# A change to a kernel

A Trainium2 kernel in raw Bass. Each change is traced through the code before it is run; then its result is given, and at the end why.

## The inputs

From the reference program:

~~~python
kernel_name = 'mk_gnn_preln_d2_gnn_r8_8e4a7e'
_drawn_inputs = setup_inputs
def setup_inputs(seed: int=0):
    np.random.seed(seed)
    _w = jnp.asarray
    def _rec_inputs():
        import jax
        import jax.numpy as jnp
        _gk = jax.random.key(seed)
        x = -0.0002117 + 1 * jax.random.normal(jax.random.fold_in(_gk, 1), (3125, 1024), jnp.float32)
        src = jax.random.randint(jax.random.fold_in(_gk, 2), (50000,), 0, 3125, jnp.int32)
        dst = jax.random.randint(jax.random.fold_in(_gk, 3), (50000,), 0, 3125, jnp.int32)
        _o = jnp.argsort(dst, stable=True)
        src = src[_o]
        dst = dst[_o]
        return (x, src, dst)
    x, src, dst = _rec_inputs()
    def _L0_gnn_setup():
        import jax, jax.numpy as jnp
        import numpy as np
        N = 3125
        E = 50000
        H = 4
        C = 256
        D_IN = 1024
        NEG_SLOPE = 0.2
        key = jax.random.key(seed)
        k1, k2, k3, k4, k5, k6 = jax.random.split(key, 6)
        x = jax.random.normal(k1, (N, D_IN), dtype=jnp.float32)
        edge_index = jax.random.randint(k2, (2, E), 0, N, dtype=jnp.int64)
        scale = 1.0 / np.sqrt(D_IN)
        W = jax.random.normal(k3, (D_IN, H * C), dtype=jnp.float32) * scale
        att_src = jax.random.normal(k4, (H, C), dtype=jnp.float32) * 0.1
        att_dst = jax.random.normal(k5, (H, C), dtype=jnp.float32) * 0.1
        bias = jax.random.normal(k6, (H * C,), dtype=jnp.float32) * 0.01
        return {'x': x, 'edge_index': edge_index, 'W': W, 'att_src': att_src, 'att_dst': att_dst, 'bias': bias}
    _L0_gnn_all = _L0_gnn_setup()
    _L0_gnn_in = {k: v for k, v in _L0_gnn_all.items() if k in ('W', 'att_src', 'att_dst', 'bias')}
    del _L0_gnn_all
    def _L1_gnn_setup():
        import jax, jax.numpy as jnp
        import numpy as np
        NEG_SLOPE = 0.1
        EPS = 1e-05
        key = jax.random.key(seed)
        k1, k2, k3, k4, k5 = jax.random.split(key, 5)
        N, E, DIN, DOUT = (1250, 20000, 1024, 1024)
        x = jax.random.normal(k1, (N, DIN), dtype=jnp.float32)
        W = jax.random.normal(k2, (DIN, DOUT), dtype=jnp.float32) * 0.02
        a = jax.random.normal(k3, (1, 2 * DOUT), dtype=jnp.float32) * 0.02
        src = jax.random.randint(k4, (E,), 0, N, dtype=jnp.int64)
        dst = jax.random.randint(k5, (E,), 0, N, dtype=jnp.int64)
        return {'x': x, 'W': W, 'a': a, 'src': src, 'dst': dst}
    _L1_gnn_all = _L1_gnn_setup()
    _L1_gnn_in = {k: v for k, v in _L1_gnn_all.items() if k in ('W', 'a')}
    del _L1_gnn_all
    return {'x': x, 'src': src, 'dst': dst, 'L0_gnn_W': _L0_gnn_in['W'], 'L0_gnn_att_src': _L0_gnn_in['att_src'], 'L0_gnn_att_dst': _L0_gnn_in['att_dst'], 'L0_gnn_bias': _L0_gnn_in['bias'], 'L1_gnn_W': _L1_gnn_in['W'], 'L1_gnn_a': _L1_gnn_in['a']}
def setup_inputs(seed=0):
    import zlib
    import numpy as np
    out = dict(_drawn_inputs(seed))
    spreads = {}
    factors = {'L0_gnn_bias': 7.729, 'L1_gnn_a': 4.539}
    for name, (base, spread) in spreads.items():
        noise = np.random.default_rng([zlib.crc32(name.encode()), seed]).standard_normal(out[name].shape)
        drawn = base * np.exp(spread * noise) if base else spread * noise
        out[name] = jnp.asarray(drawn.astype(out[name].dtype))
    for name, factor in factors.items():
        out[name] = (out[name] * factor).astype(out[name].dtype)
    return out
~~~

## The kernel

This version passes the check below. Parts that the changes do not touch are left out, as marked.

~~~python
from contextlib import ExitStack
import concourse.bass as bass
from concourse import mybir
F32 = mybir.dt.float32
F32R = mybir.dt.float32r
BF16 = mybir.dt.bfloat16
F16 = mybir.dt.float16
U32 = mybir.dt.uint32
I32 = mybir.dt.int32
ALU = mybir.AluOpType
ACT = mybir.ActivationFunctionType
AX_X = mybir.AxisListType.X
P = 128
N = 3125
D = 1024
H = 4
C = D // H
E = 50000
SLOPE0 = 0.2
SLOPE1 = 0.1
LN_EPS = 1e-5
SUM_EPS = 1e-5
NEG = -1.0e30
TILES = -(-N // P)
NP = TILES * P
TAIL = N - (TILES - 1) * P
KC = D // P
HALF = 512
CX = C + 1
GT = 5
G = TILES // GT
GW = GT * P
EP = 125
ER = E // EP
# ... lines 35 to 42 stand in the diff
def hold(eng, passed, sem, value):
    eng.wait_ge(sem, value)
    eng.sem_inc(passed, 1)
def build(nc, x, src, dst, w0, att_src, att_dst, bias, w1, a1, out):
    counts = nc.dram_tensor("counts", [NP * NP, 1], F32, kind="Internal").ap()
    table = nc.dram_tensor("edge_table", [NP * NP, 1], F32, kind="Internal").ap()
    table2 = table.rearrange("(d s) o -> d (s o)", s=NP)
    arow_d = nc.dram_tensor("a_src_rows", [H * TILES, P], F32, kind="Internal").ap()
    trow_d = nc.dram_tensor("dst_term_rows", [G * 2 * H * GT, P], F32, kind="Internal").ap()
    agg_d = nc.dram_tensor("attention_sums", [H, NP, CX], F32, kind="Internal").ap()
    x1_d = nc.dram_tensor("x1", [NP, D], F32, kind="Internal").ap()
    alrow_d = nc.dram_tensor("al_rows", [TILES, P], F32, kind="Internal").ap()
    low_d = nc.dram_tensor("h2_low", [NP, D], F32R, kind="Internal").ap()
    ctx = ExitStack()
    with ctx:
        ident = ctx.enter_context(nc.sbuf_tensor("ident", [P, P], F32))
        crowded = ctx.enter_context(nc.sbuf_tensor("crowded", [P, 1], I32))
        with ExitStack() as both:
            xp = both.enter_context(nc.sbuf_tensor("xp", [P, TILES, H, CX], F32))
            a_src = both.enter_context(nc.sbuf_tensor("a_src", [P, TILES * H], F32))
            a_dst = both.enter_context(nc.sbuf_tensor("a_dst", [P, TILES * H], F32))
            with ExitStack() as edges:
                key = edges.enter_context(nc.sbuf_tensor("key", [P, EX], F32))
                phase1(nc, x, src, dst, w0, att_src, att_dst, table, table2, arow_d,
                       ident, xp, a_src, a_dst, key, crowded)
                any_edges(nc, table, counts, ident, key, crowded)
            phase2(nc, table2, arow_d, trow_d, agg_d, ident, xp, a_src, a_dst)
        with ExitStack() as both:
            h2 = both.enter_context(nc.sbuf_tensor("h2", [P, TILES * D], F32R))
            al = both.enter_context(nc.sbuf_tensor("al", [P, TILES], F32))
            ar = both.enter_context(nc.sbuf_tensor("ar", [P, TILES], F32))
            phase3(nc, x, bias, w1, a1, agg_d, x1_d, alrow_d, low_d, ident, h2, al, ar)
            phase4(nc, table2, alrow_d, x1_d, low_d, ident, h2, ar, out)
def phase1(nc, x, src, dst, w0, att_src, att_dst, table, table2, arow_d,
           ident, xp, a_src, a_dst, key, crowded):
    ctx = ExitStack()
    with ctx:
        def sb(name, shape, dt=F32):
            return ctx.enter_context(nc.sbuf_tensor(name, shape, dt))
        def sem(name):
            return ctx.enter_context(nc.semaphore(name))
        w_sb = sb("w0_sb", [P, KC, D])
        att_bc = sb("att_bc", [P, 2, D])
        xt = [sb(f"xt{k}", [P, D]) for k in range(2)]
        ht = [sb(f"ht{k}", [P, D]) for k in range(2)]
        hT = [sb(f"hT{k}", [P, KC, P]) for k in range(2)]
        stats = sb("stats", [P, 2, 6])
        mv = sb("mv", [P, 2])
        std = sb("std", [P, 1])
        rstd = sb("rstd", [P, 1])
        nbias = sb("nbias", [P, 1])
        prod = sb("prod", [P, C])
        asd = [sb(f"asd{k}", [P, 2, H]) for k in range(2)]
        a_hm = sb("a_hm", [P, H * TILES])
        a_rows = sb("a_rows", [H * TILES, P])
        neg = sb("neg", [P, 1, GW])
        e_src = sb("e_src", [P, EX], I32)
        e_dst = sb("e_dst", [P, EX], I32)
        equal = [sb(f"equal{k}", [P, HALO + ER], BF16) for k in range(2)]
        later = sb("later", [P, ER], BF16)
        before = sb("before", [P, ER], BF16)
        back = sb("back", [P, 2, ER])
        bad = sb("bad", [P, 1])
        bad_all = sb("bad_all", [P, 1])
        lnc = sb("lnc", [P, ER])
        skip = sb("skip", [P, ER])
        idx = sb("idx", [P, ER], U32)
        idx_st = [sb(f"idx_st{k}", [P, EB], U32) for k in range(2)]
        lnc_st = [sb(f"lnc_st{k}", [P, EB]) for k in range(2)]
        eps = sb("eps", [P, 1])
        tp = ctx.enter_context(nc.psum_tensor("tp", [P, KC * P], F32))
        mm = [ctx.enter_context(nc.psum_tensor(f"mm{k}", [P, D], F32)) for k in range(2)]
        edges_in = sem("edges_in")
        weights_in = sem("weights_in")
        x_in = [sem(f"x_in{k}") for k in range(2)]
        neg_set = sem("neg_set")
        ones_set = sem("ones_set")
        table_clear = sem("table_clear")
        consts = sem("consts")
        stats_done = sem("stats_done")
        aggr_done = sem("aggr_done")
        std_done = sem("std_done")
        rstd_done = sem("rstd_done")
        norm_done = sem("norm_done")
        h_done = sem("h_done")
        h_used = sem("h_used")
        hT_done = sem("hT_done")
        mm_done = sem("mm_done")
        xp_copied = sem("xp_copied")
        scored = sem("scored")
        scores_kept = sem("scores_kept")
        a_hm_done = sem("a_hm_done")
        a_T_done = sem("a_T_done")
        a_rows_done = sem("a_rows_done")
        a_rows_out = sem("a_rows_out")
        pads_set = sem("pads_set")
        key_done = sem("key_done")
        compared = sem("compared")
        tallied = sem("tallied")
        edge_math = sem("edge_math")
        bad_set = sem("bad_set")
        bad_done = sem("bad_done")
        bad_summed = sem("bad_summed")
        ln_in = sem("ln_in")
        ln_done = sem("ln_done")
        idx_done = sem("idx_done")
        staged = sem("staged")
        lnc_out = [sem(f"lnc_out{k}") for k in range(2)]
        passed = sem("passed_phase1")
        block = ctx.enter_context(nc.Block())
        @block.sync
        def _(sp):
            sp.sem_inc(h_done, 2)
            sp.wait_ge(pads_set, 2)
            for e_sb, e_in in ((e_dst, dst), (e_src, src)):
                near = e_in.rearrange("(p t) -> p t", t=ER)
                sp.dma_start(e_sb[0:EP, HALO:HALO + ER], near).then_inc(edges_in, 16)
                sp.dma_start(e_sb[1:EP, 0:HALO], near[0:EP - 1, ER - HALO:ER]).then_inc(edges_in, 16)
                sp.dma_start(e_sb[0:EP - 1, HALO + ER:EX], near[1:EP, 0:HALO]).then_inc(edges_in, 16)
# ... lines 162 to 167 stand in the diff
            for k, att in enumerate((att_src, att_dst)):
                sp.dma_start(att_bc[:, k, :],
                             att.rearrange("h c -> (h c)").rearrange("(o n) -> o n", o=1).to_broadcast([P, D]))\
                    .then_inc(weights_in, 16)
            with sp.Fori(1, TILES // 2) as r:
                i = r * 2
                for k in range(2):
                    load(i + k, k)
            load(TILES - 1, 0, TAIL)
            sp.wait_ge(a_rows_done, 1)
            sp.dma_start(arow_d, a_rows[:, :]).then_inc(a_rows_out, 16)
            sp.wait_ge(a_rows_out, 16)
        @block.gpsimd
        def _(pool):
            pool.memset(neg[:, :, :], NEG).then_inc(neg_set, 1)
            pool.memset(ident[:, :], 0.0).then_inc(consts, 1)
            pool.wait_ge(consts, 1)
            pool.affine_select(out=ident[:, :], in_=ident[:, :], compare_op=ALU.not_equal, fill=1.0,
                               base=0, pattern=[[-1, P]], channel_multiplier=1).then_inc(consts, 1)
            pool.wait_ge(bad_done, 1)
            pool.partition_all_reduce(bad_all[:, :], bad[:, :], P, bass.bass_isa.ReduceOp.add)\
                .then_inc(bad_summed, 1)
            pool.wait_ge(table_clear, 16 * TILES)
            pool.wait_ge(idx_done, 1)
            pool.wait_ge(ln_done, 2)
            def write_counts(b, k):
                cols = bass.ds(b * EB, EB)
                pool.tensor_copy(idx_st[k][:, :], idx[:, cols]).then_inc(staged, 1)
                pool.tensor_copy(lnc_st[k][:, :], lnc[:, cols]).then_inc(staged, 1)
                hold(pool, passed, staged, 2 * b + 2)
                for j in range(EB):
                    pool.indirect_dma_start(
                        out=table, out_offset=bass.IndirectOffsetOnAxis(ap=idx_st[k][:, j:j + 1], axis=0),
                        in_=lnc_st[k][:, j:j + 1], in_offset=None,
                        bounds_check=NP * NP - 1, oob_is_err=False).then_inc(lnc_out[k], 16)
            blocks = ER // EB
            for k in range(2):
                write_counts(k, k)
            with pool.Fori(1, blocks // 2) as r:
                b = r * 2
                for k in range(2):
                    hold(pool, passed, lnc_out[k], b * (8 * EB))
                    write_counts(b + k, k)
            for k in range(2):
                pool.wait_ge(lnc_out[k], ER * 8)
        @block.scalar
        def _(act):
            def normalise(i, k):
                act.wait_ge(aggr_done, i + 1)
                act.activation(std[:, :], mv[:, 1:2], ACT.Sqrt, bias=eps[:, :]).then_inc(std_done, 1)
                act.wait_ge(norm_done, i + 1)
                act.wait_ge(h_used, i + 1)
                act.activation(ht[k][:, :], xt[k][:, :], ACT.Relu, bias=nbias[:, :], scale=rstd[:, :])\
                    .then_inc(h_done, 1)
            def keep_transposed(i, k):
                act.wait_ge(h_used, i + 3)
                act.wait_ge(mm_done, i + 1)
                act.activation(hT[k][:, :, :].rearrange("p k n -> p (k n)"), tp[:, :], ACT.Copy)\
                    .then_inc(hT_done, 1)
            def keep_xp(i, k):
# ... lines 228 to 251 stand in the diff
                    keep_transposed(i + k + 1, 1 - k)
                    normalise(i + k + 2, k)
                    keep_xp(i + k, k)
            keep_transposed(TILES - 2, 1)
            normalise(TILES - 1, 0)
            keep_xp(TILES - 3, 0)
            keep_transposed(TILES - 1, 0)
            keep_xp(TILES - 2, 1)
            keep_xp(TILES - 1, 0)
            act.wait_ge(a_T_done, 1)
            act.activation(a_rows[:, :], tp[0:H * TILES, 0:P], ACT.Copy).then_inc(a_rows_done, 1)
        @block.vector
        def _(dve):
            dve.memset(e_dst[:, :], -1).then_inc(pads_set, 1)
            dve.memset(e_src[:, :], -1).then_inc(pads_set, 1)
            dve.memset(later[:, :], 0.0).then_inc(tallied, 1)
            dve.memset(before[:, :], 0.0).then_inc(tallied, 1)
            dve.memset(xp[:, :, :, C:CX], 1.0).then_inc(ones_set, 1)
            dve.memset(eps[:, :], LN_EPS).then_inc(ones_set, 1)
            def statistics(i, k, rounds):
                dve.wait_ge(x_in[k], rounds * 16)
                for j in range(2):
                    dve.bn_stats(stats[:, j, :], xt[k][:, j * HALF:(j + 1) * HALF]).then_inc(stats_done, 1)
                hold(dve, passed, stats_done, 2 * i + 2)
                dve.bn_aggr(mv[:, :], stats[:, :, :].rearrange("p a b -> p (a b)")).then_inc(aggr_done, 1)
                dve.wait_ge(std_done, i + 1)
                dve.reciprocal(rstd[:, :], std[:, :]).then_inc(rstd_done, 1)
                dve.wait_ge(rstd_done, i + 1)
                dve.scalar_tensor_tensor(out=nbias[:, :], in0=mv[:, 0:1], scalar=-1.0, in1=rstd[:, :],
                                         op0=ALU.mult, op1=ALU.mult).then_inc(norm_done, 1)
                dve.wait_ge(h_done, i + 3)
            def score(i, k):
                dve.wait_ge(mm_done, i + 3)
                for h in range(H):
                    for j in range(2):
                        dve.tensor_tensor_reduce(out=prod[:, :], in0=mm[k][:, h * C:(h + 1) * C],
                                                 in1=att_bc[:, j, h * C:(h + 1) * C], scale=1.0, scalar=0.0,
                                                 op0=ALU.mult, op1=ALU.add, accum_out=asd[k][:, j, h:h + 1])\
                            .then_inc(scored, 1)
                        dve.wait_ge(scored, i * (2 * H) + 2 * h + j + 1)
                dve.tensor_copy(a_src[:, bass.ds(i * H, H)], asd[k][:, 0, :]).then_inc(scores_kept, 1)
                dve.tensor_copy(a_dst[:, bass.ds(i * H, H)], asd[k][:, 1, :]).then_inc(scores_kept, 1)
            mine = slice(HALO, HALO + ER)
            def compare(k, slot):
                dve.tensor_tensor(equal[slot][:, :], key[:, 0:HALO + ER], key[:, bass.ds(k, HALO + ER)],
                                  ALU.is_equal).then_inc(compared, 1)
            def tally(k, slot):
                dve.wait_ge(compared, k)
                dve.wait_ge(tallied, k * 2)
                dve.tensor_tensor(later[:, :], later[:, :], equal[slot][:, mine], ALU.add).then_inc(tallied, 1)
                dve.tensor_tensor(before[:, :], before[:, :], equal[slot][:, bass.ds(k * -1 + HALO, ER)],
                                  ALU.add).then_inc(tallied, 1)
            def two_comparisons(r):
                k = r * 2 + 1
                for j in range(2):
                    dve.wait_ge(tallied, (k + j) * 2)
                    compare(k + j + 1, 1 - j)
                    tally(k + j, j)
            def index_edges():
                dve.tensor_tensor(back[:, 0, :], e_dst[:, mine], e_dst[:, HALO - 1:HALO + ER - 1],
                                  ALU.subtract).then_inc(edge_math, 1)
                dve.tensor_tensor(back[:, 1, :], e_dst[:, mine], e_dst[:, 0:ER],
                                  ALU.subtract).then_inc(edge_math, 1)
                dve.wait_ge(edge_math, 2)
                dve.tensor_scalar(back[:, 0, :], back[:, 0, :], 0.0, None, ALU.is_lt).then_inc(edge_math, 1)
                dve.tensor_scalar(back[:, 1, :], back[:, 1, :], 1.0, None, ALU.is_lt).then_inc(edge_math, 1)
                dve.wait_ge(edge_math, 4)
                dve.tensor_reduce(bad[0:EP, :], back[0:EP, :, :].rearrange("p a b -> p (a b)"), AX_X, ALU.max)\
                    .then_inc(bad_done, 1)
                dve.wait_ge(bad_done, 1)
                dve.wait_ge(tallied, 2 * HALO)
                dve.tensor_scalar(lnc[:, :], later[:, :], 1.0, None, ALU.add).then_inc(ln_in, 1)
                dve.tensor_scalar(back[:, 0, :], key[:, mine], 0.0, None, ALU.is_lt).then_inc(edge_math, 1)
                dve.wait_ge(edge_math, 5)
                dve.tensor_tensor(back[:, 0, :], back[:, 0, :], before[:, :], ALU.add).then_inc(edge_math, 1)
                dve.wait_ge(bad_summed, 1)
                dve.wait_ge(edge_math, 6)
                dve.tensor_scalar(back[:, 0, :], back[:, 0, :], bad_all[:, :], None, ALU.add)\
                    .then_inc(edge_math, 1)
                dve.tensor_copy(crowded[:, :], bad_all[:, :]).then_inc(edge_math, 1)
                dve.wait_ge(edge_math, 8)
                dve.tensor_scalar(skip[:, :], back[:, 0, :], 0.0, OOB, ALU.is_gt, ALU.mult)\
                    .then_inc(edge_math, 1)
                dve.wait_ge(edge_math, 9)
                dve.tensor_tensor(idx[:, :], skip[:, :], key[:, mine], ALU.add).then_inc(idx_done, 1)
                dve.wait_ge(ln_done, 1)
                dve.scalar_tensor_tensor(out=lnc[:, :], in0=later[:, :], scalar=0.5, in1=lnc[:, :],
                                         op0=ALU.is_gt, op1=ALU.mult).then_inc(ln_done, 1)
            dve.memset(bad[:, :], 0.0).then_inc(bad_set, 1)
            dve.wait_ge(bad_set, 1)
            dve.wait_ge(edges_in, 96)
            dve.scalar_tensor_tensor(out=key[:, :], in0=e_dst[:, :], scalar=float(NP), in1=e_src[:, :],
# ... lines 344 to 356 stand in the diff
                    statistics(r * 2 + k + 2, k, r + 2)
                    score(r * 2 + k, k)
            statistics(TILES - 1, 0, TILES // 2 + 1)
            score(TILES - 3, 0)
            score(TILES - 2, 1)
            score(TILES - 1, 0)
            dve.wait_ge(scores_kept, 2 * TILES)
            dve.tensor_copy(a_hm[:, :].rearrange("p (h t) -> p h t", h=H),
                            a_src[:, :].rearrange("p (t h) -> p h t", h=H)).then_inc(a_hm_done, 1)
        @block.tensor
        def _(pe):
            def transpose_h(i, k):
                pe.wait_ge(h_done, i + 3)
                pe.wait_ge(hT_done, i)
                for c in range(KC):
                    last = pe.transpose(tp[:, c * P:(c + 1) * P], ht[k][:, c * P:(c + 1) * P], ident[:, :])
                last.then_inc(h_used, 1)
            def project(i, k):
                pe.wait_ge(hT_done, i + 1)
                pe.wait_ge(xp_copied, i + 1)
                for c in range(KC):
                    for f in range(2):
                        last = pe.matmul(mm[k][:, f * HALF:(f + 1) * HALF], hT[k][:, c, :],
                                         w_sb[:, c, f * HALF:(f + 1) * HALF], start=c == 0, stop=c == KC - 1)
                last.then_inc(mm_done, 1)
            pe.sem_inc(xp_copied, 2)
            pe.wait_ge(consts, 2)
            pe.wait_ge(weights_in, 48)
            transpose_h(0, 0)
            with pe.Fori(0, TILES // 2) as r:
                i = r * 2
                for k in range(2):
                    transpose_h(i + k + 1, 1 - k)
                    project(i + k, k)
            project(TILES - 1, 0)
            pe.wait_ge(a_hm_done, 1)
            pe.wait_ge(hT_done, TILES)
            pe.transpose(tp[0:H * TILES, 0:P], a_hm[:, :], ident[:, :]).then_inc(a_T_done, 1)
def any_edges(nc, table, counts, ident, key, crowded):
    with ExitStack() as ctx:
        flag = nc.values_load(crowded[0:1, 0:1], min_val=0, max_val=P)
        ctx.enter_context(nc.If(flag > 0))
        ctx.enter_context(ExitStack())
        def sb(name, shape, dt=F32):
            return ctx.enter_context(nc.sbuf_tensor(name, shape, dt))
        def sem(name):
            return ctx.enter_context(nc.semaphore(name))
        zeros = sb("zeros", [P, NP])
        below = sb("below", [P, P])
        col = sb("col", [P, 1])
        spread = sb("spread", [P, P])
        same = sb("same", [P, P])
        same_low = sb("same_low", [P, P])
        times = sb("times", [P, 1])
        first = sb("first", [P, 1])
        skip1 = sb("skip1", [P, 1])
        idx1 = sb("idx1", [P, 1], U32)
        seen = sb("seen", [P, 1])
        ln_seen = sb("ln_seen", [P, 1])
        turned = ctx.enter_context(nc.psum_tensor("turned", [P, P], F32))
        set_up = sem("set_up")
        zeroed = sem("zeroed")
        col_math = sem("col_math")
        turned_done = sem("turned_done")
        idx_ready = sem("idx_ready")
        seen_clear = sem("seen_clear")
        seen_in = sem("seen_in")
        seen_done = sem("seen_done")
        ln_seen_done = sem("ln_seen_done")
        written = sem("written")
        col_written = sem("col_written")
        passed = sem("passed_any_edges")
        block = ctx.enter_context(nc.Block())
        @block.sync
        def _(sp):
            sp.wait_ge(set_up, 1)
            with sp.Fori(0, TILES) as i:
                sp.dma_start(rows(counts.rearrange("(d s) o -> d (s o)", s=NP), i), zeros[:, :])\
                    .then_inc(zeroed, 16)
        @block.gpsimd
        def _(pool):
# ... lines 438 to 444 left out
            with pool.Fori(0, ER) as c:
# ... lines 446 to 459 left out
        def _(act):
            with act.Fori(0, ER) as c:
                act.wait_ge(seen_done, c + 1)
                act.activation(ln_seen[:, :], seen[:, :], ACT.Ln).then_inc(ln_seen_done, 1)
        @block.tensor
        def _(pe):
            with pe.Fori(0, ER) as c:
# ... lines 467 to 469 left out
        def _(dve):
            dve.wait_ge(set_up, 3)
            with dve.Fori(0, ER) as c:
# ... lines 473 to 475 left out
                step(1, dve.tensor_copy(col[:, :], key[:, bass.ds(c + HALO, 1)]))
                step(2, dve.tensor_copy(spread[:, :], col[:, :].to_broadcast([P, P])))
# ... lines 478 to 489 left out
def phase2(nc, table2, arow_d, trow_d, agg_d, ident, xp, a_src, a_dst):
# ... lines 491 to 502 left out
    assert VS >= H and CW <= GW and CH * CW == NP and ITEMS % 2 == 0 and STEPS % VS == 0 and COPY < STEPS - 1
# ... lines 504 to 509 left out
    with ctx:
        def sb(name, shape, dt=F32):
            return ctx.enter_context(nc.sbuf_tensor(name, shape, dt))
        def sem(name):
            return ctx.enter_context(nc.semaphore(name))
# ... lines 515 to 517 left out
        L = sb("L", [P, TILES, GW])
        t12 = [sb(f"t12_{k}", [P, 2, GW]) for k in range(2)]
        v = [sb(f"v{k}", [P, GW]) for k in range(VS)]
# ... lines 521 to 563 left out
        def _(sp):
            def load_item(g, item, first=False):
                c, dt = divmod(item, GT)
                if dt == 0 and first:
                    if c >= 2:
                        hold(sp, passed, maxed, (item - GT) * H + H)
                    for h in range(H):
                        sp.dma_start(a_src_chunk(c, h, first),
                                     arow_v[h:h + 1, c * CW:(c + 1) * CW].to_broadcast([P, CW])).then_inc(bc2_in[c % 2], 16)
                elif dt == 0:
                    hold(sp, passed, maxed, (g * ITEMS + item) * H + H)
                    sp.dma_start(bc[:, :, :], arow_v[:, c * CW:(c + 1) * CW].rearrange("(o h) c -> o h c", o=1)
                                 .to_broadcast([P, H, CW])).then_inc(bc_in, 16)
                hold(sp, passed, maxed, (g * ITEMS + item) * H)
                sp.dma_start(nat[item % 2][:, :], table2[bass.ds(g * GW + dt * P, P), c * CW:(c + 1) * CW])\
                    .then_inc(nat_in[item % 2], 16)
            def store_sums(g, h):
                unit = g * H + h
                hold(sp, passed, acc_free, unit * GT + 2 * GT)
                sp.dma_start(agg_d[h, bass.ds(g * GW, GW), :].rearrange("(t p) c -> p t c", p=P),
                             stage[:, :, :]).then_inc(agg_out, 16)
            def load_terms(g, h, first=False):
# ... lines 586 to 588 left out
                sp.dma_start(t12[h % 2][:, :, :],
                               rows_g.rearrange("(k h t) p -> h k (t p)", k=2, h=H)[h:h + 1, :, :]
                               .to_broadcast([P, 2, GW])).then_inc(t12_in[h % 2], 16)
# ... lines 592 to 616 left out
            with sp.Fori(1, G - 1) as g:
                group(g, True)
            group(G - 1, False)
            store_sums(G - 1, H - 1)
            sp.wait_ge(agg_out, 16 * G * H + 16)
        @block.gpsimd
        def _(pool):
            def load_block(g, s):
                hold(pool, passed, L_turned, g * TILES + max(s + 1, 2))
                pool.dma_start(blk[s % 2][:, :, :],
                               table2[bass.ds(g * GW, GW), s * P:(s + 1) * P].rearrange("(t p) c -> p t c", p=P))\
                    .then_inc(blk_in[s % 2], 16)
            pool.sem_inc(L_turned, 2)
            with pool.Fori(0, G) as g:
# ... lines 631 to 633 left out
        def _(act):
# ... lines 635 to 639 left out
            def fill(g, s):
                act.wait_ge(L_turned, g * TILES + s + 3)
                act.activation(L[:, s, :], lt[:, 0:GW], ACT.Copy).then_inc(L_filled, 1)
# ... lines 643 to 661 left out
            with act.Fori(0, G - 1) as g:
                group(g, True)
            group(G - 1, False)
        @block.tensor
        def _(pe):
# ... lines 667 to 700 left out
            with pe.Fori(0, G - 1) as g:
                group(g, True)
            group(G - 1, False)
        @block.vector
        def _(dve):
# ... lines 706 to 795 left out
            with dve.Fori(1, G - 1) as g:
                group(g, True)
            group(G - 1, False)
            keep_sums(G - 1, H - 1)
def phase3(nc, x, bias, w1, a1, agg_d, x1_d, alrow_d, low_d, ident, h2, al, ar):
    HC = KC // 2
    ctx = ExitStack()
    with ctx:
        def sb(name, shape, dt=F32):
            return ctx.enter_context(nc.sbuf_tensor(name, shape, dt))
        def sem(name):
            return ctx.enter_context(nc.semaphore(name))
# ... lines 808 to 834 left out
        x_in = [sem(f"xb_in{k}") for k in range(2)]
# ... lines 836 to 862 left out
        def _(sp):
            def load_x(i, k, rounds, size=P):
                hold(sp, passed, h_done, i + 1)
                hold(sp, passed, x1_out[k], rounds * 16)
                sp.dma_start(xt[k][0:size, :], rows(x, i, size)).then_inc(x_in[k], 16)
# ... lines 868 to 871 left out
            def store(i, k):
                hold(sp, passed, x1_done, i + 1)
                sp.dma_start(rows(x1_d, i), xt[k][:, :]).then_inc(x1_out[k], 16)
# ... lines 875 to 881 left out
            sp.dma_start(bias_bc[:, :], bias.rearrange("(o n) -> o n", o=1).to_broadcast([P, D]))\
# ... lines 883 to 890 left out
            sp.dma_start(a_bc[:, :, :].rearrange("p k n -> p (k n)"), a1.to_broadcast([P, 2 * D])).then_inc(a_in, 16)
            with sp.Fori(0, TILES // 2 - 1) as r:
# ... lines 893 to 907 left out
        def _(pool):
            with pool.Fori(0, TILES) as i:
                hold(pool, passed, low_done, i + 3)
                pool.dma_start(rows(low_d, i), low[:, :]).then_inc(low_out, 16)
            pool.wait_ge(low_out, 16 * TILES)
        @block.scalar
        def _(act):
# ... lines 915 to 938 left out
            with act.Fori(0, TILES // 2 - 1) as r:
# ... lines 940 to 956 left out
        def _(dve):
            def finish_layer(i, k, rounds):
# ... lines 959 to 966 left out
                dve.wait_ge(x_in[k], rounds * 16)
# ... lines 968 to 1030 left out
            with dve.Fori(1, TILES // 2 - 1) as r:
# ... lines 1032 to 1039 left out
        def _(pe):
# ... lines 1041 to 1062 left out
            with pe.Fori(0, TILES // 2) as r:
# ... lines 1064 to 1072 left out
def phase4(nc, table2, alrow_d, x1_d, low_d, ident, h2, ar, out):
# ... lines 1074 to 1081 left out
    with ctx:
        def sb(name, shape, dt=F32):
            return ctx.enter_context(nc.sbuf_tensor(name, shape, dt))
        def sem(name):
            return ctx.enter_context(nc.semaphore(name))
# ... lines 1087 to 1090 left out
        w = [sb(f"w{k}", [P, GW]) for k in range(WS)]
        w_high = [sb(f"w_high{k}", [P, GW], F32R) for k in range(WS)]
        w_low = [sb(f"w_low{k}", [P, GW], F32R) for k in range(WS)]
        h2_low = [sb(f"h2_low{k}", [P, HALF], F32R) for k in range(WS)]
        raw = [sb(f"raw{k}", [P, GW]) for k in range(2)]
        w_sum = sb("w_sum", [P, GW])
# ... lines 1097 to 1131 left out
        def _(sp):
            def load_L(g, n):
# ... lines 1134 to 1137 left out
                sp.dma_start(w[n % WS][:, :], table2[dt * P:(dt + 1) * P, bass.ds(g * GW, GW)])\
                    .then_inc(L_in[n % WS], 16)
            def load_x1(g, f, last=False):
                hold(sp, passed, y_out, (g * 2 + f) * 16 + (32 if last and f == 1 else 16))
                sp.dma_start(y[:, :, :], x1_d[bass.ds(g * GW, GW), f * HALF:(f + 1) * HALF]
                             .rearrange("(t p) c -> p t c", p=P)).then_inc(x1_in, 16)
            def store(g, f, last=False):
# ... lines 1145 to 1147 left out
                sp.dma_start(out[bass.ds(g * GW, whole * P), cols].rearrange("(t p) c -> p t c", p=P),
# ... lines 1149 to 1164 left out
            sp.dma_start(neg_al[:, :], alrow_d.rearrange("t p -> (t p)").rearrange("(o n) -> o n", o=1)
                         .to_broadcast([P, NP])).then_inc(al_in, 16)
            group(0, first=True)
            with sp.Fori(1, G - 1) as g:
                group(g)
            group(G - 1, last=True)
            store(G - 1, 1, last=True)
            sp.wait_ge(y_out, 16 + 16 * (2 * G + 2))
        @block.gpsimd
        def _(pool):
            with pool.Fori(0, G) as g:
# ... lines 1176 to 1181 left out
        def _(act):
# ... lines 1183 to 1225 left out
            with act.Fori(1, G) as g:
                group(g)
            round_weights(G - 1, STEPS - 1)
            keep(G - 1, 1)
            exp_minus(2 * G - 1)
        @block.vector
        def _(dve):
            def score(g, n):
                dt = n % TILES
                cols = bass.ds(g * GW, GW)
# ... lines 1236 to 1303 left out
            with dve.Fori(1, G) as g:
                group(g)
            for n in range(STEPS - LAG, STEPS):
                split_weights(G - 1, n)
            add_plus(2 * G - 1, 1)
            finish(2 * G - 1)
        @block.tensor
        def _(pe):
# ... lines 1312 to 1344 left out
            with pe.Fori(0, G) as g:
# ... lines 1346 to 1363 left out
~~~

## The check

Each version is built for the chip and then run in the instruction-level simulator with its race detector on. The run must end, and the outputs must be finite and agree with the reference within bounds. A version can fail by a data race, a semaphore race, a deadlock, NaN or inf, wrong values, a read of memory that it has not written, or a refusal by the build. The simulator fills memory that was never written with NaN and refuses most reads of bytes that still belong to an earlier tile. The race detector takes semaphore waits and drains, with what follows from them, as order. Queue order serves between TensorE's matmuls and transposes, except in the row-tile case below; on another engine it does not order a compute instruction's write after an earlier compute instruction's read, whatever the distance. It also counts as data races, when nothing orders them, two engines on one PSUM bank and 32-partition quadrant, reads included; two matmuls from different row tiles of one tiling mode into one bank and quadrant; and two Pool instructions in which different Q7 cores both read or both write the same 16 partitions, the cores being counted from each operand's start partition. A wait on an engine's compute instruction covers its earlier compute instructions. Most reads of SBUF or PSUM bytes last written under another tensor's name are refused, padding included.

## Change 1, to the kernel above

~~~diff
--- before.py
+++ after.py
@@ -35,8 +35,8 @@
 HALO = 49
 EX = HALO + ER + HALO
 OOB = float(1 << 25)
+LOAD_AFTER = 22
 EB = 20
-FIRST = 6
 assert TILES == G * GT and EP * ER == E and ER % (2 * EB) == 0 and HALO % 2 == 1
 def rows(table, tile, size=P):
     return table[bass.ds(tile * P, size), :]
@@ -162,6 +162,7 @@
             def load(i, k, size=P):
                 hold(sp, passed, h_done, i + 1)
                 sp.dma_start(xt[k][0:size, :], rows(x, i, size)).then_inc(x_in[k], 16)
+            sp.wait_ge(table_clear, 16 * LOAD_AFTER)
             for k in range(2):
                 load(k, k)
             sp.dma_start(w_sb[:, :, :], w0.rearrange("(k p) n -> p k n", p=P)).then_inc(weights_in, 16)
@@ -228,24 +229,18 @@
                 act.wait_ge(scores_kept, 2 * i + 2)
                 act.activation(xp[:, i, :, 0:C], mm[k][:, :].rearrange("p (h c) -> p h c", h=H), ACT.Copy)\
                     .then_inc(xp_copied, 1)
-            def clear(i):
-                act.dma_start(rows(table2, i).rearrange("p (g w) -> p g w", w=GW),
-                              neg[:, :, :].to_broadcast([P, G, GW])).then_inc(table_clear, 16)
             act.sem_inc(h_used, 2)
             act.sem_inc(mm_done, 2)
             act.wait_ge(neg_set, 1)
-            for k in range(2):
-                act.wait_ge(x_in[k], 16)
-            with act.Fori(0, TILES // 2) as i:
-                clear(i)
+            with act.Fori(0, TILES) as i:
+                act.dma_start(rows(table2, i).rearrange("p (g w) -> p g w", w=GW),
+                              neg[:, :, :].to_broadcast([P, G, GW])).then_inc(table_clear, 16)
+            act.wait_ge(ln_in, 1)
+            act.activation(lnc[:, :], lnc[:, :], ACT.Ln).then_inc(ln_done, 1)
             act.wait_ge(ones_set, 2)
             normalise(0, 0)
             normalise(1, 1)
-            with act.Fori(TILES // 2, TILES) as i:
-                clear(i)
             keep_transposed(0, 0)
-            act.wait_ge(ln_in, 1)
-            act.activation(lnc[:, :], lnc[:, :], ACT.Ln).then_inc(ln_done, 1)
             with act.Fori(0, TILES // 2 - 1) as r:
                 i = r * 2
                 for k in range(2):
@@ -344,13 +339,11 @@
                                      op0=ALU.mult, op1=ALU.add).then_inc(key_done, 1)
             dve.wait_ge(key_done, 1)
             compare(1, 0)
-            with dve.Fori(0, FIRST) as r:
+            with dve.Fori(0, HALO // 2) as r:
                 two_comparisons(r)
+            index_edges()
             statistics(0, 0, 1)
             statistics(1, 1, 1)
-            with dve.Fori(FIRST, HALO // 2) as r:
-                two_comparisons(r)
-            index_edges()
             dve.wait_ge(weights_in, 48)
             with dve.Fori(0, TILES // 2 - 1) as r:
                 for k in range(2):
~~~

### Trace

1. The hunks, in order.
   - Constants: `FIRST` goes and `LOAD_AFTER = 22` arrives.
   - SP: a new `sp.wait_ge(table_clear, 16 * LOAD_AFTER)` stands before the x loads, so its value is 352.
   - ACT: the two waits on `x_in[k]` go. The two half loops of `clear` become one loop of 25 DMAs into `table2`. The `Ln` on `lnc` moves before `ones_set`, `normalise(0, 0)` and `normalise(1, 1)`.
   - DVE: the comparison loop is whole again (24 trips), then `index_edges()`, then `statistics(0, 0, 1)` and `statistics(1, 1, 1)`.

2. Constants. Each `two_comparisons(r)` handles k = 2r+1 and 2r+2. Before, r ran 0..5, then 6..23. After, it runs 0..23. The printed uses of `FIRST` are all removed; the left-out lines belong to parts the change does not touch. `TILES` is ceil(3125/128) = 25, so 22 lies below the number of clears and the wait can be satisfied.

3. DVE loop counts. The memsets of `later` and `before` give `tallied` = 2.
   - r = 0: wait `tallied` >= 2, compare(2, 1), tally(1, 0), which takes it to 4. Then wait 4, compare(3, 0), tally(2, 1), which takes it to 6.
   - r = 12: k = 25, the waits are 50 and 52, and it ends at 54.
   - r = 23: k = 47, the waits are 94 and 96, and it ends at 98.
   - `index_edges` waits for `2 * HALO` = 98, the exact final count.
   The sequence of comparisons is the same as before with only the statistics lifted out, so the values in `later` and `before` do not change. `equal[slot]` is overwritten only after the `tallied` wait that covers its last reader.

4. Can moving `index_edges` ahead of the statistics close a cycle? It waits for `bad_summed`, which Pool gives after `bad_done`. Pool's earlier work is two memsets and the select, so that comes. It waits for `ln_done` 1, which ACT gives after `neg_set`, the 25 DMA issues and `ln_in`. `ln_in` is raised by the DVE inside `index_edges`, before it waits for `ln_done`. ACT no longer has `normalise` in front of the `Ln`, so nothing there needs the statistics. No cycle is found.

5. Does the new SP wait close one? SP issues the six edge loads first, and then waits for `table_clear`. The clears need only `neg_set`. `e_dst` and `e_src` are already requested, so DVE's `edges_in` 96 is met. The x loads then pass `hold(sp, passed, h_done, i + 1)` with 1 and 2 from the initial `sp.sem_inc(h_done, 2)`. DVE's statistics wait for `x_in[k]` 16 and get it. Progress is sound.

6. Removed waits on `x_in[k]` in ACT: do they leave a read of `xt[k]` uncovered? `normalise(i, k)` waits for `norm_done` i+1. DVE raises that only after `dve.wait_ge(x_in[k], rounds * 16)`. ACT's read of `xt[k]` therefore follows the load. The write of `mv` by the second statistics call waits at `h_done` i+3 = 3, after `normalise(0, 0)` has read `mv`, `nbias` and `rstd`. That order is kept.

7. The moved `Ln`: `lnc` is written by DVE with `ln_in`, read and written by ACT after `ln_in` 1, and then rewritten by DVE after `ln_done` 1. Pool waits for `ln_done` 2. `normalise` reads `eps` after `ones_set` 2, which still precedes it. No read of unwritten bytes is introduced, and no tensor is added.

8. Data in the table. The scatter by Pool waits for `table_clear` 16*25 = 400, the sum of all increments, so every clear has landed before it. The x loads touch neither `table` nor `neg`, so the new SP wait guards no data. A data race does not arise from it.

9. Is the new wait determined as a semaphore event? ACT issues 25 DMAs in `act.Fori(0, TILES)`, each `.then_inc(table_clear, 16)`, with no wait between them. SP waits for 352 out of 400. At clear 22 nothing stops clears 22, 23 and 24 (from zero) from already being in flight. The Trainium skill's page on DMA (bandwidth and descriptors) says that each DMA raises its semaphore by pieces from up to 16 engines that finish independently, and that completion is not FIFO per issuing engine. It also warns that a count for one DMA can be filled by a later one's early engines when they share a semaphore.
   A concrete schedule: clears 0..20 complete (336), clear 21 has 10 of its 16 pieces, and clear 22 has 6. The sum is 352 and SP passes with clear 21 unfinished. Another schedule reaches 352 through clear 21 in full. Different increments meet the same wait.

10. Could another line order those increments? Between iterations ACT has only the DMA start, and the wait before the loop, `act.wait_ge(neg_set, 1)`, orders none of them among themselves. The remaining wait on this semaphore is Pool's at 400, which takes the full sum and is unambiguous.

11. A comparison with the other DMA semaphores in the printed code. `edges_in` is awaited at 96 = 6*16 and `weights_in` at 48 = 3*16, both complete sums. `lnc_out[k]` is split by parity: `b * (8 * EB)` at b = 2 is 320 = 20*16, exactly the block issued on that semaphore so far. At b = 4 it is 640, again all that was issued. `x_in[k]` has one load in flight at a time because of `h_done`. The wait at 352 is the one printed place where later increments of the same semaphore may be outstanding and unordered.

12. Remaining places. The PE's waits for `consts` 2, `weights_in` 48 and `h_done` are untouched. PSUM `tp` and `mm` keep the same users. `keep_transposed(0, 0)` now follows `normalise(1, 1)` directly. It waits for `h_used` 3, which the PE raises from 2 after the first transpose, as `h_done` 3 allows.

13. Weighing. Values, data order and progress all hold under the traced schedules. The wait for 352 of 400 on a semaphore fed by 25 unordered DMAs is ambiguous on any schedule, although it protects no data. The forecast is a semaphore race reported at `sp.wait_ge(table_clear, 16 * LOAD_AFTER)`. The remaining doubt is whether the detector treats DMAs of one queue as completing in order.

Verdict before the run: it fails with a semaphore race (chance of passing: 22 in 100).

### Result

The version failed with a semaphore race.

~~~text
SemaphoreRace: SP (I-62) waits for semaphore $106 table_clear >= 352, which can be met by Activation (I-435) (incremented it to 16), Activation (I-435) (incremented it to 32), Activation (I-435) (incremented it to 48), Activation (I-435) (incremented it to 64), Activation (I-435) (incremented it to 80), Activation (I-435) (incremented it to 96), Activation (I-435) (incremented it to 112), Activation (I-435) (incremented it to 128), Activation (I-435) (incremented it to 144), Activation (I-435) (incremented it to 160), Activation (I-435) (incremented it to 176), Activation (I-435) (incremented it to 192), Activation (I-435) (incremented it to 208), Activation (I-435) (incremented it to 224), Activation (I-435) (incremented it to 240), Activation (I-435) (incremented it to 256), Activation (I-435) (incremented it to 272), Activation (I-435) (incremented it to 288), Activation (I-435) (incr
~~~

## Trying a fix

Step 9 found it: SP (I-62) waits for 352 on `table_clear`, while all 25 clears of Activation (I-435) may be in flight. The cut message lists them. The first `LOAD_AFTER` clears need a semaphore of their own, so SP awaits its full sum and ACT never stalls.

~~~diff
--- before.py
+++ after.py
@@ -118,4 +118,5 @@
         neg_set = sem("neg_set")
         ones_set = sem("ones_set")
+        first_clear = sem("first_clear")
         table_clear = sem("table_clear")
         consts = sem("consts")
@@ -163,5 +164,5 @@
                 hold(sp, passed, h_done, i + 1)
                 sp.dma_start(xt[k][0:size, :], rows(x, i, size)).then_inc(x_in[k], 16)
-            sp.wait_ge(table_clear, 16 * LOAD_AFTER)
+            sp.wait_ge(first_clear, 16 * LOAD_AFTER)
             for k in range(2):
                 load(k, k)
@@ -189,5 +190,6 @@
             pool.partition_all_reduce(bad_all[:, :], bad[:, :], P, bass.bass_isa.ReduceOp.add)\
                 .then_inc(bad_summed, 1)
-            pool.wait_ge(table_clear, 16 * TILES)
+            pool.wait_ge(first_clear, 16 * LOAD_AFTER)
+            pool.wait_ge(table_clear, 16 * (TILES - LOAD_AFTER))
             pool.wait_ge(idx_done, 1)
             pool.wait_ge(ln_done, 2)
@@ -233,7 +235,11 @@
             act.sem_inc(mm_done, 2)
             act.wait_ge(neg_set, 1)
-            with act.Fori(0, TILES) as i:
+            def clear(i, cleared):
                 act.dma_start(rows(table2, i).rearrange("p (g w) -> p g w", w=GW),
-                              neg[:, :, :].to_broadcast([P, G, GW])).then_inc(table_clear, 16)
+                              neg[:, :, :].to_broadcast([P, G, GW])).then_inc(cleared, 16)
+            with act.Fori(0, LOAD_AFTER) as i:
+                clear(i, first_clear)
+            with act.Fori(LOAD_AFTER, TILES) as i:
+                clear(i, table_clear)
             act.wait_ge(ln_in, 1)
             act.activation(lnc[:, :], lnc[:, :], ACT.Ln).then_inc(ln_done, 1)
~~~

`first_clear` receives 22 increments of 16, exactly the 352 that SP and Pool await. `table_clear` receives three, the 48 that Pool awaits, so no later increment can fill either wait. Pool's scatter still follows all 25 clears. One more semaphore is taken, which should fit. The moved `Ln` and `index_edges` close no cycle in the printed code, so a hidden second fault is the main, small doubt. Chance of passing: 92 in 100.

The patched version passed the check.

The run confirms the split: SP awaits all 352 of `first_clear`, and Pool awaits 352 and 48. It shows nothing of a chip, where the patched version was not run. The patch cures the fault and gives up one semaphore, with no overlap lost. "The cut message lists them" goes too far: the printed part reaches 288, 18 clears. "ACT never stalls" holds only between clears; `act.wait_ge(ln_in, 1)` still holds it.

## Why change 1 failed

A wait for part of a semaphore's increments races when a later increment is ordered neither after the wait nor after the increments that it counted, and can fill the wait in place of one of them. The message applies this rule, and the Trainium skill's DMA page supports it. Before the change only Pool waited on `table_clear`, for the full 400.

On a chip the wait could pass before clear 21 has landed, but it guards no data: the x loads touch neither `neg` nor the table, and Pool's scatter waits for 400. By the code, only the load timing would shift, so only the checker objects (not run on a chip).

The trace in hindsight. The forecast of a semaphore race was right. Steps 9 and 10 decided it, and step 8 holds in that the wait guards no data. The result settles step 13's doubt for this wait: the detector does not take the increments of these clears, issued by one engine with no wait between them, as landing in order. The patched version keeps the new order of `index_edges`, the `Ln` and the statistics, and its pass agrees with steps 3 to 7 finding no fault there.

To carry over. When a change adds a wait for part of the increments of one semaphore, compare the awaited value with everything that may already be issued on it. If a later increment is ordered neither after the wait nor after the increments that it counts, and can fill the wait in place of one of them, the partial count does not tell which of them have come, even when the wait serves only timing.
